# A change to a kernel

A Trainium2 kernel in raw Bass for eight cores. Each change is traced through the code before it is run; then its result is given, and at the end why.

## The inputs

From the reference program:

~~~python
kernel_name = 'mk_prb_d1_jaxref_1024_58c630'
def setup_inputs(seed: int = 0):
    np.random.seed(seed)
    _w = jnp.asarray
    def _L0_attn_setup():
        import math
        import jax, jax.numpy as jnp
        import numpy as np
        N_HEADS = 16
        D_EMBED = 1024
        key = jax.random.key(seed)
        ks = jax.random.split(key, 5)
        b, l, d = (2, 2048, D_EMBED)
        return {'x': jax.random.normal(ks[0], (b, l, d), dtype=jnp.float32), 'w_in': jax.random.normal(ks[1], (3 * d, d), dtype=jnp.float32) * 0.02, 'b_in': jax.random.normal(ks[2], (3 * d,), dtype=jnp.float32) * 0.02, 'w_out': jax.random.normal(ks[3], (d, d), dtype=jnp.float32) * 0.02, 'b_out': jax.random.normal(ks[4], (d,), dtype=jnp.float32) * 0.02}
    _L0_attn_in = _L0_attn_setup()
    def _L0_ffn_setup():
        import jax, jax.numpy as jnp
        import numpy as np
        TOP_K = 2
        key = jax.random.key(seed)
        ks = jax.random.split(key, 6)
        B, T, H, E, F = (2, 2048, 1024, 8, 4096)
        s = 0.02
        return {'hidden_states': jax.random.normal(ks[0], (B, T, H), dtype=jnp.float32), 'router_w': jax.random.normal(ks[1], (E, H), dtype=jnp.float32) * s, 'w1': jax.random.normal(ks[2], (E, F, H), dtype=jnp.float32) * s, 'b1': jax.random.normal(ks[3], (E, F), dtype=jnp.float32) * s, 'w2': jax.random.normal(ks[4], (E, H, F), dtype=jnp.float32) * s, 'b2': jax.random.normal(ks[5], (E, H), dtype=jnp.float32) * s}
    _L0_ffn_in = _L0_ffn_setup()
    _d = {
        "L0_attn_x": _L0_attn_in["x"],
        "L0_attn_w_in": _L0_attn_in["w_in"],
        "L0_attn_b_in": _L0_attn_in["b_in"],
        "L0_attn_w_out": _L0_attn_in["w_out"],
        "L0_attn_b_out": _L0_attn_in["b_out"],
        "L0_ffn_router_w": _L0_ffn_in["router_w"],
        "L0_ffn_w1": _L0_ffn_in["w1"],
        "L0_ffn_b1": _L0_ffn_in["b1"],
        "L0_ffn_w2": _L0_ffn_in["w2"],
        "L0_ffn_b2": _L0_ffn_in["b2"],
    }
    _x0 = _d["L0_attn_x"]
    _d["L0_attn_x"] = jax.random.normal(jax.random.fold_in(jax.random.key(seed), 1), (8, 2048, 1024), dtype=_x0.dtype)
    del _x0
    return _d
~~~

## The kernel

This version passes the check below. Lines that stand in the diff are not repeated here, as marked.

~~~python
import numpy as np
import concourse.bass as bass
import concourse.mybir as mybir
from concourse.bass_utils import run_bass_kernel_spmd
F32 = mybir.dt.float32
BF16 = mybir.dt.bfloat16
AF = mybir.ActivationFunctionType
ALU = mybir.AluOpType
AX = mybir.AxisListType.X
# ... lines 10 to 59 stand in the diff
    d_bvc = nc.dram_tensor("bvc", [128, NFC], F32, kind="ExternalInput").ap()
    d_wo = nc.dram_tensor("wo", [D, D], F32, kind="ExternalInput").ap()
    d_b2b = nc.dram_tensor("b2b", [E + 1, D], F32, kind="ExternalInput").ap()
    d_rout = nc.dram_tensor("rout", [D, E], F32, kind="ExternalInput").ap()
    d_w1 = nc.dram_tensor("w1r", [E, NF1C, 128, NFC, 128], F32, kind="ExternalInput").ap()
    d_b1c = nc.dram_tensor("b1c", [128, NF1C, E], F32, kind="ExternalInput").ap()
    d_w2 = nc.dram_tensor("w2r", [E, NF1C, 128, D], F32, kind="ExternalInput").ap()
    d_iden = nc.dram_tensor("iden", [128, 128], F32, kind="ExternalInput").ap()
    d_out = nc.dram_tensor("out", [T, D], F32, kind="ExternalOutput").ap()
    A = nc.alloc_sbuf_tensor
    xnF = A("xnF", [128, NFC * T], BF16).ap()
    optF = A("optF", [128, NFC * T], BF16).ap()
    vg = A("vg", [128, 32768], BF16).ap()
    scr = A("scr", [128, 8192], F32).ap()
    xsq = scr[:, 6144:7168]
    mixed = scr
    wvw = A("wvw", [128, 8192], BF16).ap()
    w1sl = wvw[:, 0:4096]
    w2sl = wvw[:, 4096:8192]
    wvf_sl = wvw[:, 6144:8192]
    wo_sb = A("wo_sb", [128, NFC * 1024], BF16).ap()
    x_rot = A("x_rot", [128, 2 * 1024], F32).ap()
    xnt = scr[:, 0:2048]
    wmapE = A("wmapE", [16, T], BF16).ap()
    b2b_sb = A("b2b_sb", [16, D], BF16).ap()
    rout_sb = A("rout_sb", [128, NFC * E], BF16).ap()
    b1c_sb = A("b1c_sb", [128, NF1C * E], F32).ap()
    bvc_sb = A("bvc_sb", [128, NFC], F32).ap()
    iden_f = scr[:, 7168:7296]
# ... lines 89 to 98 stand in the diff
    P67 = nc.alloc_psum_tensor("P67", [128, 1024], F32).ap()
# ... lines 100 to 488 stand in the diff
    w_in = np.asarray(inputs["L0_attn_w_in"], np.float32)
    b_in = np.asarray(inputs["L0_attn_b_in"], np.float32)
    w_out = np.asarray(inputs["L0_attn_w_out"], np.float32)
    b_out = np.asarray(inputs["L0_attn_b_out"], np.float32)
    rw = np.asarray(inputs["L0_ffn_router_w"], np.float32)
    w1 = np.asarray(inputs["L0_ffn_w1"], np.float32)
    b1 = np.asarray(inputs["L0_ffn_b1"], np.float32)
    w2 = np.asarray(inputs["L0_ffn_w2"], np.float32)
    b2 = np.asarray(inputs["L0_ffn_b2"], np.float32)
    Ar = w_in.reshape(NH, 192, D)
    wvf2 = Ar[:, 128:192, :].reshape(D, D).T
    wvf = np.ascontiguousarray(
        wvf2.reshape(NFC, 128, NFC, 128).transpose(2, 0, 1, 3))
    bvc = np.ascontiguousarray(
        b_in.reshape(NH, 192)[:, 128:192].reshape(NFC, 128).T)
    wo = np.ascontiguousarray(w_out.T)
    b2b = np.ascontiguousarray(np.concatenate([b2, b_out[None, :]], axis=0))
    rout = np.ascontiguousarray(rw.T)
    w1r = np.ascontiguousarray(
        w1.reshape(E, NF1C, 128, NFC, 128).transpose(0, 1, 4, 3, 2))
    b1c = np.ascontiguousarray(b1.reshape(E, NF1C, 128).transpose(2, 1, 0))
    w2r = np.ascontiguousarray(w2.reshape(E, D, NF1C, 128).transpose(0, 2, 3, 1))
    iden = np.eye(128, dtype=np.float32)
    return dict(wvf=wvf, bvc=bvc, wo=wo, b2b=b2b, rout=rout,
                w1r=w1r, b1c=b1c, w2r=w2r, iden=iden)
def kernel(**inputs):
    x = np.ascontiguousarray(np.asarray(inputs["L0_attn_x"], np.float32))
    w = _prep(inputs)
    if "nc" not in _CACHE:
        _CACHE["nc"] = build_nc()
    nc = _CACHE["nc"]
    in_maps = [dict(x=np.ascontiguousarray(x[c]), **w) for c in range(8)]
    res = run_bass_kernel_spmd(nc, in_maps, core_ids=list(range(8)))
    return np.stack([np.asarray(res.results[c]["out"]) for c in range(8)], axis=0)
~~~

## The check

Each version is built for the chip and then run in the instruction-level simulator with its race detector on. The run must end, and the outputs must be finite and agree with the reference within bounds. A version can fail by a data race, a semaphore race, a deadlock, NaN or inf, wrong values, a read of memory that it has not written, or a refusal by the build. The simulator fills memory that was never written with NaN and refuses most reads of bytes that still belong to an earlier tile. The race detector takes semaphore waits and drains, with what follows from them, as order. Queue order serves between TensorE's matmuls and transposes, except in the row-tile case below; on another engine it does not order a compute instruction's write after an earlier compute instruction's read, whatever the distance. It also counts as data races, when nothing orders them, two engines on one PSUM bank and 32-partition quadrant, reads included; two matmuls from different row tiles of one tiling mode into one bank and quadrant; and two Pool instructions in which different Q7 cores both read or both write the same 16 partitions, the cores being counted from each operand's start partition. A wait on an engine's compute instruction covers its earlier compute instructions. Most reads of SBUF or PSUM bytes last written under another tensor's name are refused, padding included.

## Change 1, to the kernel above

~~~diff
--- before.py
+++ after.py
@@ -10,50 +10,13 @@
 T = 2048
 D = 1024
 NH = 16
-DH = 64
 E = 8
 F = 4096
 NFC = 8
 NF1C = 32
 NTT = 16
 EPS = 1e-5
-ENGINES = ("tensor", "scalar", "vector", "gpsimd", "sync")
-class Plan:
-    def __init__(self, nc):
-        self.nc = nc
-        self.streams = {e: [] for e in ENGINES}
-        self.sem = {}
-        self.cnt = {}
-        self.waited = {e: {} for e in ENGINES}
-    def mksem(self, *names):
-        for n in names:
-            self.sem[n] = self.nc.alloc_semaphore(n)
-            self.cnt[n] = 0
-    def wait(self, eng, name, val=None):
-        v = self.cnt[name] if val is None else val
-        if v <= 0 or self.waited[eng].get(name, -1) >= v:
-            return
-        self.waited[eng][name] = v
-        s = self.sem[name]
-        self.streams[eng].append(lambda En, s=s, v=v: En.wait_ge(s, v))
-    SELF_SEM = {"vector": "dve", "scalar": "act"}
-    def do(self, eng, fn, inc=None, inc_by=1):
-        own = self.SELF_SEM.get(eng)
-        if own is not None:
-            self.wait(eng, own)
-            if inc is None:
-                inc, inc_by = own, 1
-        if inc is None:
-            self.streams[eng].append(fn)
-            return None
-        self.cnt[inc] += inc_by
-        tok = self.cnt[inc]
-        s = self.sem[inc]
-        self.streams[eng].append(
-            lambda En, fn=fn, s=s, n=inc_by: fn(En).then_inc(s, n)
-        )
-        return tok
-def build_nc(phases="ABC", dbg=False):
+def build_nc():
     nc = bass.Bass("TRN2", target_bir_lowering=False)
     d_x = nc.dram_tensor("x", [T, D], F32, kind="ExternalInput").ap()
     d_wvf = nc.dram_tensor("wvf", [NFC, NFC, 128, 128], F32, kind="ExternalInput").ap()
@@ -89,10 +52,7 @@
     wmap_sb = A("wmap_sb", [128, NTT * E], F32).ap()
     st = scr[:, 7904:7920]
     tsc = scr[:, 7872:7904]
-    if dbg:
-        d_dbg_xnF = nc.dram_tensor("dbg_xnF", [128, NFC * T], F32, kind="ExternalOutput").ap()
-        d_dbg_optF = nc.dram_tensor("dbg_optF", [128, NFC * T], F32, kind="ExternalOutput").ap()
-        d_dbg_wmap = nc.dram_tensor("dbg_wmap", [128, NTT * E], F32, kind="ExternalOutput").ap()
+    eps_col = st[:, 15:16]
     P01 = nc.alloc_psum_tensor("P01", [128, 1024], F32).ap()
     P23 = nc.alloc_psum_tensor("P23", [128, 1024], F32).ap()
     P45 = nc.alloc_psum_tensor("P45", [128, 1024], F32).ap()
@@ -100,389 +60,365 @@
     SP = [P01, P23]
     W2B = [P01[:, 0:512], P01[:, 512:1024], P23[:, 0:512], P23[:, 512:1024],
            P45[:, 0:512], P45[:, 512:1024], P67[:, 0:512], P67[:, 512:1024]]
-    p = Plan(nc)
-    p.mksem("pe", "act", "dve", "dx0", "dx1", "dq0", "dq1", "dw1a", "dw1b",
-            "dw2a", "dw2b", "dw2c", "dw2d", "dcst", "dwv", "dwo", "do0", "do1",
-            "ddbg")
-    DX = ("dx0", "dx1")
-    DQ = ("dq0", "dq1")
-    DW1 = ("dw1a", "dw1b")
-    DW2 = ("dw2a", "dw2b", "dw2c", "dw2d")
-    DO = ("do0", "do1")
-    for fn in (
-        lambda g: g.dma_start(iden_f, d_iden),
-        lambda g: g.dma_start(b2b_sb[0:E + 1, :], d_b2b),
-        lambda g: g.dma_start(rout_sb.rearrange("p (c e) -> p c e", c=NFC),
-                              d_rout.rearrange("(c p) e -> p c e", p=128)),
-        lambda g: g.dma_start(bvc_sb, d_bvc),
-        lambda g: g.dma_start(b1c_sb.rearrange("p (c e) -> p c e", c=NF1C), d_b1c),
-    ):
-        p.do("gpsimd", fn, inc="dcst", inc_by=16)
-    n_cst = p.cnt["dcst"]
-    for fc in range(NFC):
-        p.do("gpsimd", lambda g, fc=fc: g.dma_start(
-            wo_sb[:, fc * 1024:(fc + 1) * 1024], d_wo[fc * 128:(fc + 1) * 128, :]),
-            inc="dwo", inc_by=16)
-    p.do("vector", lambda v: v.memset(wmapE, 1.0))
-    p.do("vector", lambda v: v.memset(st[:, 15:16], EPS))
-    eps_col = st[:, 15:16]
-    DO_B = "B" in phases
-    DO_C = "C" in phases
-    tok_vev = {}
-    tok_vproj = {"last": None}
-    pair_last = {0: None, 1: None}
-    def wait_pair(pidx):
-        if pair_last[pidx] is not None:
-            sem, tok = pair_last[pidx]
-            p.wait("tensor", sem, tok)
-    def set_pair(pidx, sem, tok):
-        pair_last[pidx] = (sem, tok)
-    nqv = {0: 0, 1: 0}
-    tok_vpmm = {}
-    def emit_vproj(ts):
-        for vc in range(NFC):
-            idx = 8 * ts + vc
-            pair = SP[idx % 2]
-            sl = vc % 2
-            prev = (ts, vc - 2) if vc >= 2 else ((ts - 1, 6 + vc) if ts >= 1 else None)
-            if prev is not None:
-                p.wait("gpsimd", "pe", tok_vpmm[prev])
-            nqv[sl] += 1
-            p.do("gpsimd", lambda g, vc=vc, sl=sl: g.dma_start(
-                wvf_sl[:, sl * 1024:(sl + 1) * 1024].rearrange(
-                    "p (c n) -> p c n", c=NFC),
-                d_wvf[vc].rearrange("c p n -> p c n")), inc=DQ[sl], inc_by=16)
-            wait_pair(idx % 2)
-            p.wait("tensor", DQ[sl], 16 * nqv[sl])
-            p.wait("tensor", "dve", tok_xnFev[4 * ts + 3])
-            vps = pair[:, 0:512]
-            for fc in range(NFC):
-                tok = p.do("tensor", lambda t, fc=fc, sl=sl, ts=ts, vps=vps:
-                           t.matmul(
-                    vps,
-                    wvf_sl[:, sl * 1024 + fc * 128: sl * 1024 + (fc + 1) * 128],
-                    xnF[:, fc * T + ts * 512: fc * T + (ts + 1) * 512],
-                    start=(fc == 0), stop=(fc == NFC - 1)),
-                    inc=("pe" if fc == NFC - 1 else None))
-            tok_vpmm[(ts, vc)] = tok
-            p.wait("scalar", "pe", tok)
-            tok_vev[idx] = p.do("scalar", lambda s, vc=vc, ts=ts, vps=vps:
-                                s.activation(
-                optF[:, vc * T + ts * 512: vc * T + (ts + 1) * 512],
-                vps, AF.Identity, bias=bvc_sb[:, vc:vc + 1]), inc="act")
-            set_pair(idx % 2, "act", tok_vev[idx])
-    tok_xnt = {}
-    tok_tr = {}
-    tok_xnFev = {}
-    tok_wmapTev = {}
-    tok_vevac = {}
-    tok_vproj = {}
-    nx = {0: 0, 1: 0}
-    def emit_A(tt):
-        par = tt % 2
-        if tt >= 2:
-            p.wait("sync", "dve", tok_xnt[tt - 2])
-        nx[par] += 1
-        p.do("sync", lambda sy, tt=tt, par=par: sy.dma_start(
-            x_rot[:, par * 1024:(par + 1) * 1024], d_x[tt * 128:(tt + 1) * 128, :]),
-            inc=DX[par], inc_by=16)
-        xt = x_rot[:, par * 1024:(par + 1) * 1024]
-        p.wait("vector", DX[par], 16 * nx[par])
-        if tt >= 2:
-            p.wait("vector", "pe", tok_tr[tt - 2])
-        p.do("vector", lambda v, xt=xt: v.reduce_sum(st[:, 0:1], xt, axis=AX))
-        p.do("vector", lambda v: v.tensor_scalar_mul(st[:, 1:2], st[:, 0:1], 1.0 / D))
-        p.do("vector", lambda v, xt=xt: v.tensor_mul(xsq, xt, xt))
-        p.do("vector", lambda v: v.reduce_sum(st[:, 2:3], xsq, axis=AX))
-        p.do("vector", lambda v: v.tensor_scalar_mul(st[:, 3:4], st[:, 2:3], 1.0 / D))
-        tok_var = p.do("vector", lambda v: v.scalar_tensor_tensor(
-            st[:, 4:5], st[:, 1:2], st[:, 1:2], st[:, 3:4], ALU.mult, ALU.subtract),
-            inc="dve")
-        p.wait("scalar", "dve", tok_var)
-        p.do("scalar", lambda s: s.activation(st[:, 5:6], st[:, 4:5], AF.Ln,
-                                              scale=-1.0, bias=eps_col))
-        tok_rstd = p.do("scalar", lambda s: s.activation(st[:, 6:7], st[:, 5:6],
-                                                         AF.Exp, scale=-0.5),
-                        inc="act")
-        xnt_t = xnt[:, par * 1024:(par + 1) * 1024]
-        p.wait("vector", "act", tok_rstd)
-        tok_xnt[tt] = p.do("vector", lambda v, xt=xt, xnt_t=xnt_t: v.tensor_scalar(
-            xnt_t, xt, st[:, 1:2], st[:, 6:7], ALU.subtract, ALU.mult), inc="dve")
-        p.wait("tensor", "dcst", n_cst)
-        p.wait("tensor", "dve", tok_xnt[tt])
-        if tt >= 1:
-            p.wait("tensor", "dve", tok_xnFev[tt - 1])
-        for fc in range(NFC):
-            tok = p.do("tensor", lambda t, fc=fc, xnt_t=xnt_t: t.transpose(
-                P67[:, fc * 128:(fc + 1) * 128], xnt_t[:, fc * 128:(fc + 1) * 128],
-                iden_f), inc=("pe" if fc == NFC - 1 else None))
-        tok_trans = tok
-        tok_tr[tt] = tok_trans
-        p.wait("vector", "pe", tok_trans)
-        tok_xnFev[tt] = p.do("vector", lambda v, tt=tt: v.tensor_copy(
-            xnF.rearrange("p (c t) -> p c t", c=NFC)[:, :, tt * 128:(tt + 1) * 128],
-            P67.rearrange("p (c t) -> p c t", c=NFC)), inc="dve")
-        logit_ps = P45[:, 0:8]
-        if tt >= 1:
-            p.wait("tensor", "dve", tok_wmapTev[tt - 1])
-        p.wait("tensor", "dve", tok_xnFev[tt])
-        for fc in range(NFC):
-            tok = p.do("tensor", lambda t, fc=fc, tt=tt: t.matmul(
-                logit_ps, xnF[:, fc * T + tt * 128: fc * T + (tt + 1) * 128],
-                rout_sb[:, fc * E:(fc + 1) * E],
-                start=(fc == 0), stop=(fc == NFC - 1)),
-                inc=("pe" if fc == NFC - 1 else None))
-        tok_rmm = tok
-        L, m1, L2, m2 = tsc[:, 0:8], tsc[:, 8:16], tsc[:, 16:24], tsc[:, 24:32]
-        p.wait("vector", "pe", tok_rmm)
-        p.do("vector", lambda v, L=L: v.tensor_copy(L, logit_ps))
-        p.do("vector", lambda v, L=L: v.reduce_max(st[:, 7:8], L, axis=AX))
-        p.do("vector", lambda v, L=L, m1=m1: v.tensor_single_scalar(
-            m1, L, st[:, 7:8], ALU.is_equal))
-        p.do("vector", lambda v, L=L, m1=m1, L2=L2: v.scalar_tensor_tensor(
-            L2, m1, -1e9, L, ALU.mult, ALU.add))
-        p.do("vector", lambda v, L2=L2: v.reduce_max(st[:, 8:9], L2, axis=AX))
-        p.do("vector", lambda v, L2=L2, m2=m2: v.tensor_single_scalar(
-            m2, L2, st[:, 8:9], ALU.is_equal))
-        tok_d = p.do("vector", lambda v: v.tensor_sub(st[:, 9:10], st[:, 8:9],
-                                                      st[:, 7:8]), inc="dve")
-        p.wait("scalar", "dve", tok_d)
-        tok_e = p.do("scalar", lambda s: s.activation(st[:, 10:11], st[:, 9:10],
-                                                      AF.Exp), inc="act")
-        p.wait("vector", "act", tok_e)
-        p.do("vector", lambda v: v.tensor_scalar_add(st[:, 11:12], st[:, 10:11], 1.0))
-        p.do("vector", lambda v: v.reciprocal(st[:, 12:13], st[:, 11:12]))
-        p.do("vector", lambda v: v.tensor_mul(st[:, 13:14], st[:, 10:11], st[:, 12:13]))
-        p.do("vector", lambda v, m2=m2: v.tensor_scalar_mul(m2, m2, st[:, 13:14]))
-        wm = wmap_sb[:, tt * E:(tt + 1) * E]
-        tok_wm = p.do("vector", lambda v, m1=m1, m2=m2, wm=wm: v.scalar_tensor_tensor(
-            wm, m1, st[:, 12:13], m2, ALU.mult, ALU.add), inc="dve")
-        wmT_ps = P45[0:E, 128:256]
-        p.wait("tensor", "dve", tok_wm)
-        tok_wt = p.do("tensor", lambda t, wm=wm: t.transpose(wmT_ps, wm, iden_f),
-                      inc="pe")
-        p.wait("vector", "pe", tok_wt)
-        tok_wmapTev[tt] = p.do("vector", lambda v, tt=tt: v.tensor_copy(
-            wmapE[0:E, tt * 128:(tt + 1) * 128], wmT_ps), inc="dve")
-        if DO_B and tt % 4 == 3:
-            emit_vproj(tt // 4)
-    nw1 = {0: 0, 1: 0}
-    nw2 = {0: 0, 1: 0, 2: 0, 3: 0}
-    tok_w1use = {}
-    tok_w2use = {}
-    tok_oev = {}
-    tok_gelu = {}
-    tok_mix = {}
-    tok_fadd = {}
-    nst = {0: 0, 1: 0}
-    last_sweep = [None]
-    tok_w2_reader = {}
-    def emit_h1_group(half, e, g):
-        sl = g % 2
-        if tok_w1use.get(sl) is not None:
-            p.wait("gpsimd", "pe", tok_w1use[sl])
-        nw1[sl] += 1
-        p.do("gpsimd", lambda gg, e=e, g=g, sl=sl: gg.dma_start(
-            w1sl[:, sl * 2048:(sl + 1) * 2048].rearrange(
-                "p (c m) -> p c m", c=2),
-            d_w1[e, 2 * g:2 * g + 2].rearrange("c p f n -> p c (f n)")),
-            inc=DW1[sl], inc_by=16)
-        for f1c in (2 * g, 2 * g + 1):
-            pair = SP[f1c % 2]
-            p.wait("tensor", DW1[sl], 16 * nw1[sl])
-            wait_pair(f1c % 2)
-            if e == 0 and half == 0:
-                p.wait("tensor", "dve", tok_xnFev[7])
-            if tok_w2_reader.get(f1c) is not None:
-                p.wait("tensor", "pe", tok_w2_reader[f1c])
-            for j in range(2):
-                for fc in range(NFC):
-                    tok = p.do("tensor",
-                               lambda t, fc=fc, f1c=f1c, j=j, sl=sl, half=half,
-                               pair=pair: t.matmul(
-                                   pair[:, j * 512:(j + 1) * 512],
-                                   w1sl[:, sl * 2048 + (f1c % 2) * 1024 +
-                                        fc * 128: sl * 2048 + (f1c % 2) * 1024 +
-                                        fc * 128 + 128],
-                                   xnF[:, fc * T + half * 1024 + j * 512:
-                                       fc * T + half * 1024 + (j + 1) * 512],
-                                   start=(fc == 0), stop=(fc == NFC - 1)),
-                               inc=("pe" if (j == 1 and fc == NFC - 1) else None))
-            tok_w1use[sl] = tok
-            p.wait("scalar", "pe", tok)
-            tok_gelu[(half, e, f1c)] = p.do(
-                "scalar", lambda s, f1c=f1c, e=e, pair=pair: s.activation(
-                    vg[:, f1c * 1024:(f1c + 1) * 1024], pair, AF.Gelu,
-                    bias=b1c_sb[:, f1c * E + e: f1c * E + e + 1]), inc="act")
-            set_pair(f1c % 2, "act", tok_gelu[(half, e, f1c)])
-    def emit_h1(half, e):
-        for g in range(NF1C // 2):
-            emit_h1_group(half, e, g)
-    def emit_outproj(half):
-        p.wait("tensor", "dwo", 16 * NFC)
-        for tl in range(8):
-            tt = half * 8 + tl
-            pair = SP[tl % 2]
-            wait_pair(tl % 2)
-            if tl < 2:
-                p.wait("tensor", "act", tok_optF_all)
-            for fc in range(NFC):
-                for j in range(2):
-                    p.do("tensor", lambda t, fc=fc, tt=tt, j=j, pair=pair: t.matmul(
-                        pair[:, j * 512:(j + 1) * 512],
-                        optF[:, fc * T + tt * 128: fc * T + (tt + 1) * 128],
-                        wo_sb[:, fc * 1024 + j * 512: fc * 1024 + (j + 1) * 512],
-                        start=(fc == 0), stop=False))
-            for j in range(2):
-                tok = p.do("tensor", lambda t, tt=tt, j=j, pair=pair: t.matmul(
-                    pair[:, j * 512:(j + 1) * 512],
-                    wmapE[0:E + 1, tt * 128:(tt + 1) * 128],
-                    b2b_sb[0:E + 1, j * 512:(j + 1) * 512],
-                    start=False, stop=True), inc=("pe" if j == 1 else None))
-            p.wait("vector", "pe", tok)
-            tok_oev[(half, tl)] = p.do("vector", lambda v, tl=tl, pair=pair:
-                                       v.tensor_copy(
-                mixed[:, tl * 1024:(tl + 1) * 1024], pair), inc="dve")
-            set_pair(tl % 2, "dve", tok_oev[(half, tl)])
-    def emit_w2(half, e):
-        for hh in range(2):
-            sweep = (half, e, hh)
-            for g in range(NF1C // 2):
-                sl = g % 4
-                if tok_w2use.get(sl) is not None:
-                    p.wait("gpsimd", "pe", tok_w2use[sl])
-                elif DO_B and sl >= 2:
-                    p.wait("gpsimd", "pe", tok_vpmm[(3, 7)])
-                nw2[sl] += 1
-                p.do("gpsimd", lambda gg, e=e, g=g, hh=hh, sl=sl: gg.dma_start(
-                    w2sl[:, sl * 1024:(sl + 1) * 1024].rearrange(
-                        "p (c n) -> p c n", c=2),
-                    d_w2[e, 2 * g:2 * g + 2, :, hh * 512:(hh + 1) * 512].rearrange(
-                        "c p n -> p c n")),
-                    inc=DW2[sl], inc_by=16)
-                for f1c in (2 * g, 2 * g + 1):
-                    p.wait("tensor", DW2[sl], 16 * nw2[sl])
-                    p.wait("tensor", "act", tok_gelu[(half, e, f1c)])
-                    for tl in range(8):
-                        if f1c == 0:
-                            if tl < 4:
-                                wait_pair(tl // 2)
-                            if last_sweep[0] is not None and \
-                                    (last_sweep[0], tl) in tok_mix:
-                                p.wait("tensor", "dve",
-                                       tok_mix[(last_sweep[0], tl)])
-                            if hh == 0 and tl >= 4 and half == 0 and e == 0:
-                                p.wait("tensor", "dve", tok_wmap_all)
-                                p.wait("tensor", "dve", tok_xnF_all)
-                        want_inc = (f1c == NF1C - 1) or (f1c % 2 == 1 and tl == 7)
-                        tok = p.do("tensor",
-                                   lambda t, f1c=f1c, tl=tl, sl=sl, hh=hh:
-                                   t.matmul(
-                                       W2B[tl],
-                                       vg[:, f1c * 1024 + tl * 128:
-                                          f1c * 1024 + (tl + 1) * 128],
-                                       w2sl[:, sl * 1024 + (f1c % 2) * 512:
-                                            sl * 1024 + (f1c % 2) * 512 + 512],
-                                       start=(f1c == 0), stop=(f1c == NF1C - 1)),
-                                   inc=("pe" if want_inc else None))
-                        if f1c == NF1C - 1:
-                            tt = half * 8 + tl
-                            p.wait("vector", "pe", tok)
-                            tok_mix[(sweep, tl)] = p.do(
-                                "vector",
-                                lambda v, tl=tl, hh=hh, tt=tt, e=e:
-                                v.scalar_tensor_tensor(
-                                    mixed[:, tl * 1024 + hh * 512:
-                                          tl * 1024 + hh * 512 + 512],
-                                    W2B[tl],
-                                    wmap_sb[:, tt * E + e: tt * E + e + 1],
-                                    mixed[:, tl * 1024 + hh * 512:
-                                          tl * 1024 + hh * 512 + 512],
-                                    ALU.mult, ALU.add), inc="dve")
-                            if tl < 4:
-                                set_pair(tl // 2, "dve", tok_mix[(sweep, tl)])
-                        tok_w2use[sl] = tok
-                    tok_w2_reader[f1c] = tok
-            last_sweep[0] = sweep
-    def emit_final(half):
-        for tl in range(8):
-            tt = half * 8 + tl
-            par = tt % 2
-            if nst[par] > 0:
-                p.wait("sync", DO[par], 16 * nst[par])
-            p.wait("sync", "dve", tok_xnt[NTT - 2 + par])
-            if tt >= 2 and (tt - 2) in tok_fadd:
-                p.wait("sync", "dve", tok_fadd[tt - 2])
-            nx[par] += 1
-            p.do("sync", lambda sy, tt=tt, par=par: sy.dma_start(
-                x_rot[:, par * 1024:(par + 1) * 1024],
-                d_x[tt * 128:(tt + 1) * 128, :]), inc=DX[par], inc_by=16)
-            p.wait("vector", DX[par], 16 * nx[par])
-            for hh in range(2):
-                p.wait("vector", "dve", tok_mix[((half, E - 1, hh), tl)])
-            tok_fadd[tt] = p.do("vector", lambda v, par=par, tl=tl: v.tensor_add(
-                x_rot[:, par * 1024:(par + 1) * 1024],
-                mixed[:, tl * 1024:(tl + 1) * 1024],
-                x_rot[:, par * 1024:(par + 1) * 1024]), inc="dve")
-            p.wait("sync", "dve", tok_fadd[tt])
-            nst[par] += 1
-            p.do("sync", lambda sy, tt=tt, par=par: sy.dma_start(
-                d_out[tt * 128:(tt + 1) * 128, :],
-                x_rot[:, par * 1024:(par + 1) * 1024]), inc=DO[par], inc_by=16)
-    for tt in range(8):
-        emit_A(tt)
-    for tt in range(8, NTT):
-        if DO_C:
-            emit_h1_group(0, 0, 2 * (tt - 8))
-            emit_h1_group(0, 0, 2 * (tt - 8) + 1)
-        emit_A(tt)
-    tok_xnF_all = tok_xnFev[NTT - 1]
-    tok_wmap_all = tok_wmapTev[NTT - 1]
-    if DO_B:
-        tok_optF_all = tok_vev[8 * 4 - 1]
-    for half in (range(2) if DO_C else []):
-        if half == 1:
-            emit_h1(1, 0)
-        emit_outproj(half)
-        emit_w2(half, 0)
-        for e in range(1, E):
-            emit_h1(half, e)
-            emit_w2(half, e)
-        emit_final(half)
-    if dbg:
-        p.wait("gpsimd", "dve", p.cnt["dve"])
-        p.wait("gpsimd", "act", p.cnt["act"])
-        p.wait("gpsimd", "pe", p.cnt["pe"])
-        dumps = [(d_dbg_wmap, wmap_sb), (d_dbg_xnF, xnF)]
-        if DO_B:
-            dumps.append((d_dbg_optF, optF))
-        for dst, s_ in dumps:
-            p.do("gpsimd", lambda g, dst=dst, s_=s_: g.dma_start(dst, s_),
-                 inc="ddbg", inc_by=16)
-        p.wait("gpsimd", "ddbg", p.cnt["ddbg"])
-    p.wait("sync", DO[0], 16 * nst[0])
-    p.wait("sync", DO[1], 16 * nst[1])
+    sem = nc.alloc_semaphore
+    dma_const = sem("dma_const")
+    dma_wo = sem("dma_wo")
+    dma_x = [sem("dma_x0"), sem("dma_x1")]
+    dma_wv = [sem("dma_wv0"), sem("dma_wv1")]
+    dma_w1 = [sem("dma_w1a"), sem("dma_w1b")]
+    dma_w2 = [sem("dma_w2a"), sem("dma_w2b"), sem("dma_w2c"), sem("dma_w2d")]
+    dma_out = [sem("dma_out0"), sem("dma_out1")]
+    pe_tr = sem("pe_tr")
+    pe_log = sem("pe_log")
+    pe_wt = sem("pe_wt")
+    pe_v = sem("pe_v")
+    pe_h = sem("pe_h")
+    pe_o = sem("pe_o")
+    pe_w2 = sem("pe_w2")
+    pe_w2t = sem("pe_w2t")
+    v_step = sem("v_step")
+    v_var = sem("v_var")
+    v_xnt = sem("v_xnt")
+    v_xnF = sem("v_xnF")
+    v_gap = sem("v_gap")
+    v_wm = sem("v_wm")
+    v_wmT = sem("v_wmT")
+    v_oev = sem("v_oev")
+    v_mix = sem("v_mix")
+    v_fin = sem("v_fin")
+    a_step = sem("a_step")
+    a_rstd = sem("a_rstd")
+    a_exp = sem("a_exp")
+    a_v = sem("a_v")
+    a_gelu = sem("a_gelu")
+    def n_h(half, e, f1c):
+        return (half * E + e) * NF1C + f1c + 1
+    def n_sweep(half, e, hh):
+        return (half * E + e) * 2 + hh
     with nc.Block() as blk:
         @blk.tensor
-        def _(En):
-            for f in p.streams["tensor"]:
-                f(En)
+        def _(t):
+            freed = [None, None]
+            def wait_pair(i):
+                if freed[i] is not None:
+                    t.wait_ge(*freed[i])
+            def vproj(ts):
+                for vc in range(NFC):
+                    idx = 8 * ts + vc
+                    vps = SP[idx % 2][:, 0:512]
+                    wait_pair(idx % 2)
+                    t.wait_ge(dma_wv[vc % 2], 16 * (idx // 2 + 1))
+                    t.wait_ge(v_xnF, 4 * ts + 4)
+                    for fc in range(NFC):
+                        mm = t.matmul(
+                            vps,
+                            wvf_sl[:, (vc % 2) * 1024 + fc * 128:(vc % 2) * 1024 + (fc + 1) * 128],
+                            xnF[:, fc * T + ts * 512:fc * T + (ts + 1) * 512],
+                            start=(fc == 0), stop=(fc == NFC - 1))
+                    mm.then_inc(pe_v, 1)
+                    freed[idx % 2] = (a_v, idx + 1)
+            def route(tt):
+                xnt_t = xnt[:, (tt % 2) * 1024:(tt % 2 + 1) * 1024]
+                t.wait_ge(dma_const, 16 * 5)
+                t.wait_ge(v_xnt, tt + 1)
+                if tt >= 1:
+                    t.wait_ge(v_xnF, tt)
+                for fc in range(NFC):
+                    mm = t.transpose(P67[:, fc * 128:(fc + 1) * 128],
+                                     xnt_t[:, fc * 128:(fc + 1) * 128], iden_f)
+                mm.then_inc(pe_tr, 1)
+                if tt >= 1:
+                    t.wait_ge(v_wmT, tt)
+                t.wait_ge(v_xnF, tt + 1)
+                for fc in range(NFC):
+                    mm = t.matmul(P45[:, 0:8], xnF[:, fc * T + tt * 128:fc * T + (tt + 1) * 128],
+                                  rout_sb[:, fc * E:(fc + 1) * E],
+                                  start=(fc == 0), stop=(fc == NFC - 1))
+                mm.then_inc(pe_log, 1)
+                t.wait_ge(v_wm, tt + 1)
+                t.transpose(P45[0:E, 128:256], wmap_sb[:, tt * E:(tt + 1) * E],
+                            iden_f).then_inc(pe_wt, 1)
+            def h1_group(half, e, g):
+                it = (half * E + e) * 16 + g
+                for f1c in (2 * g, 2 * g + 1):
+                    pair = SP[f1c % 2]
+                    t.wait_ge(dma_w1[g % 2], 16 * (it // 2 + 1))
+                    wait_pair(f1c % 2)
+                    if half == 0 and e == 0:
+                        t.wait_ge(v_xnF, 8)
+                    if half == 1 and e == 0:
+                        t.wait_ge(v_xnF, NTT)
+                    for j in range(2):
+                        for fc in range(NFC):
+                            w0 = (g % 2) * 2048 + (f1c % 2) * 1024 + fc * 128
+                            x0 = fc * T + half * 1024 + j * 512
+                            mm = t.matmul(pair[:, j * 512:(j + 1) * 512],
+                                          w1sl[:, w0:w0 + 128], xnF[:, x0:x0 + 512],
+                                          start=(fc == 0), stop=(fc == NFC - 1))
+                    mm.then_inc(pe_h, 1)
+                    freed[f1c % 2] = (a_gelu, n_h(half, e, f1c))
+            def outproj(half):
+                t.wait_ge(dma_wo, 16 * NFC)
+                t.wait_ge(a_v, 32)
+                t.wait_ge(v_wmT, NTT)
+                for tl in range(8):
+                    tt = half * 8 + tl
+                    pair = SP[tl % 2]
+                    wait_pair(tl % 2)
+                    for fc in range(NFC):
+                        for j in range(2):
+                            t.matmul(pair[:, j * 512:(j + 1) * 512],
+                                     optF[:, fc * T + tt * 128:fc * T + (tt + 1) * 128],
+                                     wo_sb[:, fc * 1024 + j * 512:fc * 1024 + (j + 1) * 512],
+                                     start=(fc == 0), stop=False)
+                    for j in range(2):
+                        mm = t.matmul(pair[:, j * 512:(j + 1) * 512],
+                                      wmapE[0:E + 1, tt * 128:(tt + 1) * 128],
+                                      b2b_sb[0:E + 1, j * 512:(j + 1) * 512],
+                                      start=False, stop=True)
+                    mm.then_inc(pe_o, 1)
+                    freed[tl % 2] = (v_oev, tt + 1)
+            def w2(half, e):
+                for hh in range(2):
+                    sw = n_sweep(half, e, hh)
+                    for g in range(NF1C // 2):
+                        for f1c in (2 * g, 2 * g + 1):
+                            t.wait_ge(dma_w2[g % 4], 16 * (sw * 4 + g // 4 + 1))
+                            t.wait_ge(a_gelu, n_h(half, e, f1c))
+                            for tl in range(8):
+                                if f1c == 0:
+                                    if tl < 4:
+                                        wait_pair(tl // 2)
+                                    if sw > 0:
+                                        t.wait_ge(v_mix, (sw - 1) * 8 + tl + 1)
+                                mm = t.matmul(
+                                    W2B[tl],
+                                    vg[:, f1c * 1024 + tl * 128:f1c * 1024 + (tl + 1) * 128],
+                                    w2sl[:, (g % 4) * 1024 + (f1c % 2) * 512:
+                                         (g % 4) * 1024 + (f1c % 2) * 512 + 512],
+                                    start=(f1c == 0), stop=(f1c == NF1C - 1))
+                                if f1c == NF1C - 1:
+                                    mm.then_inc(pe_w2t, 1)
+                                elif tl == 7 and f1c % 2 == 1:
+                                    mm.then_inc(pe_w2, 1)
+                    freed[0] = (v_mix, sw * 8 + 2)
+                    freed[1] = (v_mix, sw * 8 + 4)
+            for tt in range(NTT):
+                if tt >= 8:
+                    h1_group(0, 0, 2 * (tt - 8))
+                    h1_group(0, 0, 2 * (tt - 8) + 1)
+                route(tt)
+                if tt % 4 == 3:
+                    vproj(tt // 4)
+            for half in range(2):
+                if half == 1:
+                    for g in range(16):
+                        h1_group(1, 0, g)
+                outproj(half)
+                w2(half, 0)
+                for e in range(1, E):
+                    for g in range(16):
+                        h1_group(half, e, g)
+                    w2(half, e)
         @blk.scalar
-        def _(En):
-            for f in p.streams["scalar"]:
-                f(En)
+        def _(s):
+            def gelu(half, e, f1c):
+                n = n_h(half, e, f1c)
+                s.wait_ge(pe_h, n)
+                if n > NF1C:
+                    prev = (n - 1) // NF1C - 1
+                    if f1c >= NF1C - 2:
+                        s.wait_ge(pe_w2t, (prev * 2 + 2) * 8)
+                    else:
+                        s.wait_ge(pe_w2, (prev * 2 + 1) * 15 + f1c // 2 + 1)
+                s.activation(vg[:, f1c * 1024:(f1c + 1) * 1024], SP[f1c % 2], AF.Gelu,
+                             bias=b1c_sb[:, f1c * E + e:f1c * E + e + 1]).then_inc(a_gelu, 1)
+            for tt in range(NTT):
+                if tt >= 8:
+                    for f1c in range(4 * (tt - 8), 4 * (tt - 8) + 4):
+                        gelu(0, 0, f1c)
+                s.wait_ge(v_var, tt + 1)
+                s.activation(st[:, 5:6], st[:, 4:5], AF.Ln, scale=-1.0,
+                             bias=eps_col).then_inc(a_step, 1)
+                s.wait_ge(a_step, tt + 1)
+                s.activation(st[:, 6:7], st[:, 5:6], AF.Exp, scale=-0.5).then_inc(a_rstd, 1)
+                s.wait_ge(v_gap, tt + 1)
+                s.activation(st[:, 10:11], st[:, 9:10], AF.Exp).then_inc(a_exp, 1)
+                if tt % 4 == 3:
+                    ts = tt // 4
+                    for vc in range(NFC):
+                        idx = 8 * ts + vc
+                        s.wait_ge(pe_v, idx + 1)
+                        s.activation(optF[:, vc * T + ts * 512:vc * T + (ts + 1) * 512],
+                                     SP[idx % 2][:, 0:512], AF.Identity,
+                                     bias=bvc_sb[:, vc:vc + 1]).then_inc(a_v, 1)
+            for half in range(2):
+                for e in range(E):
+                    if half == 0 and e == 0:
+                        continue
+                    for f1c in range(NF1C):
+                        gelu(half, e, f1c)
         @blk.vector
-        def _(En):
-            for f in p.streams["vector"]:
-                f(En)
+        def _(v):
+            steps = [0]
+            def step(ins):
+                steps[0] += 1
+                ins.then_inc(v_step, 1)
+                v.wait_ge(v_step, steps[0])
+            step(v.memset(wmapE, 1.0))
+            step(v.memset(eps_col, EPS))
+            L, m1, L2, m2 = tsc[:, 0:8], tsc[:, 8:16], tsc[:, 16:24], tsc[:, 24:32]
+            for tt in range(NTT):
+                xt = x_rot[:, (tt % 2) * 1024:(tt % 2 + 1) * 1024]
+                xnt_t = xnt[:, (tt % 2) * 1024:(tt % 2 + 1) * 1024]
+                v.wait_ge(dma_x[tt % 2], 16 * (tt // 2 + 1))
+                step(v.reduce_sum(st[:, 0:1], xt, axis=AX))
+                step(v.tensor_scalar_mul(st[:, 1:2], st[:, 0:1], 1.0 / D))
+                step(v.tensor_mul(xsq, xt, xt))
+                step(v.reduce_sum(st[:, 2:3], xsq, axis=AX))
+                step(v.tensor_scalar_mul(st[:, 3:4], st[:, 2:3], 1.0 / D))
+                v.scalar_tensor_tensor(st[:, 4:5], st[:, 1:2], st[:, 1:2], st[:, 3:4],
+                                       ALU.mult, ALU.subtract).then_inc(v_var, 1)
+                if tt >= 2:
+                    v.wait_ge(pe_tr, tt - 1)
+                v.wait_ge(a_rstd, tt + 1)
+                v.tensor_scalar(xnt_t, xt, st[:, 1:2], st[:, 6:7], ALU.subtract,
+                                ALU.mult).then_inc(v_xnt, 1)
+                v.wait_ge(pe_tr, tt + 1)
+                v.tensor_copy(
+                    xnF.rearrange("p (c t) -> p c t", c=NFC)[:, :, tt * 128:(tt + 1) * 128],
+                    P67.rearrange("p (c t) -> p c t", c=NFC)).then_inc(v_xnF, 1)
+                v.wait_ge(pe_log, tt + 1)
+                step(v.tensor_copy(L, P45[:, 0:8]))
+                step(v.reduce_max(st[:, 7:8], L, axis=AX))
+                step(v.tensor_single_scalar(m1, L, st[:, 7:8], ALU.is_equal))
+                step(v.scalar_tensor_tensor(L2, m1, -1e9, L, ALU.mult, ALU.add))
+                step(v.reduce_max(st[:, 8:9], L2, axis=AX))
+                step(v.tensor_single_scalar(m2, L2, st[:, 8:9], ALU.is_equal))
+                v.tensor_sub(st[:, 9:10], st[:, 8:9], st[:, 7:8]).then_inc(v_gap, 1)
+                v.wait_ge(a_exp, tt + 1)
+                step(v.tensor_scalar_add(st[:, 11:12], st[:, 10:11], 1.0))
+                step(v.reciprocal(st[:, 12:13], st[:, 11:12]))
+                step(v.tensor_mul(st[:, 13:14], st[:, 10:11], st[:, 12:13]))
+                step(v.tensor_scalar_mul(m2, m2, st[:, 13:14]))
+                v.scalar_tensor_tensor(wmap_sb[:, tt * E:(tt + 1) * E], m1, st[:, 12:13], m2,
+                                       ALU.mult, ALU.add).then_inc(v_wm, 1)
+                v.wait_ge(pe_wt, tt + 1)
+                v.tensor_copy(wmapE[0:E, tt * 128:(tt + 1) * 128],
+                              P45[0:E, 128:256]).then_inc(v_wmT, 1)
+            for half in range(2):
+                for tl in range(8):
+                    if half == 1:
+                        v.wait_ge(v_fin, tl + 1)
+                    else:
+                        v.wait_ge(v_wmT, NTT)
+                    v.wait_ge(pe_o, half * 8 + tl + 1)
+                    v.tensor_copy(mixed[:, tl * 1024:(tl + 1) * 1024],
+                                  SP[tl % 2]).then_inc(v_oev, 1)
+                v.wait_ge(v_oev, half * 8 + 8)
+                for e in range(E):
+                    for hh in range(2):
+                        sw = n_sweep(half, e, hh)
+                        for tl in range(8):
+                            m = mixed[:, tl * 1024 + hh * 512:tl * 1024 + hh * 512 + 512]
+                            tt = half * 8 + tl
+                            v.wait_ge(pe_w2t, sw * 8 + tl + 1)
+                            if e > 0:
+                                v.wait_ge(v_mix, (sw - 2) * 8 + tl + 1)
+                            v.scalar_tensor_tensor(
+                                m, W2B[tl], wmap_sb[:, tt * E + e:tt * E + e + 1], m,
+                                ALU.mult, ALU.add).then_inc(v_mix, 1)
+                last = n_sweep(half, E - 1, 1)
+                for tl in range(8):
+                    tt = half * 8 + tl
+                    par = tt % 2
+                    xr = x_rot[:, par * 1024:(par + 1) * 1024]
+                    v.wait_ge(dma_x[par], 16 * (8 + tt // 2 + 1))
+                    v.wait_ge(v_mix, last * 8 + tl + 1)
+                    v.tensor_add(xr, mixed[:, tl * 1024:(tl + 1) * 1024],
+                                 xr).then_inc(v_fin, 1)
         @blk.gpsimd
-        def _(En):
-            for f in p.streams["gpsimd"]:
-                f(En)
+        def _(g):
+            g.dma_start(iden_f, d_iden).then_inc(dma_const, 16)
+            g.dma_start(b2b_sb[0:E + 1, :], d_b2b).then_inc(dma_const, 16)
+            g.dma_start(rout_sb.rearrange("p (c e) -> p c e", c=NFC),
+                        d_rout.rearrange("(c p) e -> p c e", p=128)).then_inc(dma_const, 16)
+            g.dma_start(bvc_sb, d_bvc).then_inc(dma_const, 16)
+            g.dma_start(b1c_sb.rearrange("p (c e) -> p c e", c=NF1C),
+                        d_b1c).then_inc(dma_const, 16)
+            for fc in range(NFC):
+                g.dma_start(wo_sb[:, fc * 1024:(fc + 1) * 1024],
+                            d_wo[fc * 128:(fc + 1) * 128, :]).then_inc(dma_wo, 16)
+            def load_wv(idx):
+                vc = idx % NFC
+                if idx >= 2:
+                    g.wait_ge(pe_v, idx - 1)
+                g.dma_start(wvf_sl[:, (vc % 2) * 1024:(vc % 2 + 1) * 1024].rearrange(
+                    "p (c n) -> p c n", c=NFC),
+                    d_wvf[vc].rearrange("c p n -> p c n")).then_inc(dma_wv[vc % 2], 16)
+            def load_w1(half, e, gr):
+                it = (half * E + e) * 16 + gr
+                if it >= 2:
+                    g.wait_ge(pe_h, 2 * (it - 1))
+                g.dma_start(w1sl[:, (gr % 2) * 2048:(gr % 2 + 1) * 2048].rearrange(
+                    "p (c m) -> p c m", c=2),
+                    d_w1[e, 2 * gr:2 * gr + 2].rearrange("c p f n -> p c (f n)")).then_inc(
+                        dma_w1[gr % 2], 16)
+            def load_w2(half, e):
+                for hh in range(2):
+                    sw = n_sweep(half, e, hh)
+                    for gr in range(16):
+                        if sw == 0 and gr == 0:
+                            g.wait_ge(pe_v, 32)
+                        if gr >= 4:
+                            g.wait_ge(pe_w2, sw * 15 + gr - 3)
+                        elif sw > 0 and gr < 3:
+                            g.wait_ge(pe_w2, (sw - 1) * 15 + 13 + gr)
+                        elif sw > 0:
+                            g.wait_ge(pe_w2t, sw * 8)
+                        g.dma_start(w2sl[:, (gr % 4) * 1024:(gr % 4 + 1) * 1024].rearrange(
+                            "p (c n) -> p c n", c=2),
+                            d_w2[e, 2 * gr:2 * gr + 2, :, hh * 512:(hh + 1) * 512].rearrange(
+                                "c p n -> p c n")).then_inc(dma_w2[gr % 4], 16)
+            for tt in range(NTT):
+                if tt >= 8:
+                    load_w1(0, 0, 2 * (tt - 8))
+                    load_w1(0, 0, 2 * (tt - 8) + 1)
+                if tt % 4 == 3:
+                    for vc in range(NFC):
+                        load_wv(8 * (tt // 4) + vc)
+            for half in range(2):
+                if half == 1:
+                    for gr in range(16):
+                        load_w1(1, 0, gr)
+                load_w2(half, 0)
+                for e in range(1, E):
+                    for gr in range(16):
+                        load_w1(half, e, gr)
+                    load_w2(half, e)
         @blk.sync
-        def _(En):
-            for f in p.streams["sync"]:
-                f(En)
+        def _(sy):
+            for tt in range(NTT):
+                if tt >= 2:
+                    sy.wait_ge(v_xnt, tt - 1)
+                sy.dma_start(x_rot[:, (tt % 2) * 1024:(tt % 2 + 1) * 1024],
+                             d_x[tt * 128:(tt + 1) * 128, :]).then_inc(dma_x[tt % 2], 16)
+            for tt in range(NTT):
+                par = tt % 2
+                xr = x_rot[:, par * 1024:(par + 1) * 1024]
+                if tt >= 2:
+                    sy.wait_ge(dma_out[par], 16 * (tt // 2))
+                else:
+                    sy.wait_ge(v_xnt, NTT - 1 + par)
+                sy.dma_start(xr, d_x[tt * 128:(tt + 1) * 128, :]).then_inc(dma_x[par], 16)
+                if tt % 2 == 1:
+                    for u in (tt - 1, tt):
+                        sy.wait_ge(v_fin, u + 1)
+                        sy.dma_start(d_out[u * 128:(u + 1) * 128, :],
+                                     x_rot[:, (u % 2) * 1024:(u % 2 + 1) * 1024]).then_inc(
+                                         dma_out[u % 2], 16)
+            sy.wait_ge(dma_out[0], 16 * 8)
+            sy.wait_ge(dma_out[1], 16 * 8)
     return nc
 _CACHE = {}
 def _prep(inputs):
~~~

### Trace

1. Hunks in order.
 - Hunk 1 drops `DH`, `ENGINES`, class `Plan` and the arguments of `build_nc`.
 - Hunk 2 drops the debug tensors and moves `eps_col = st[:, 15:16]` up.
 - Hunk 3 replaces the five generated streams and the shared semaphores pe/act/dve with hand-written engine blocks and about 37 named semaphores. SBUF and PSUM layout is unchanged. Every wait number is new, and the automatic self-wait of vector and scalar is gone.

2. Names. `build_nc()` is called without arguments, and printed `_prep` uses NH, NFC, E, NF1C, D but not `DH`. The new blocks use names defined in `build_nc` or their own block. Instructions and operands match the removed ones, so legality of operands does not move. About 37 semaphores is below the 256 on the core, of which some are reserved.

3. Vector self-order in phase A, with `step` gone from some instructions. Which are not self-waited?
 - `v_var` reads st1, st3. Vector waits `a_rstd, tt+1` next, and scalar waited `v_var, tt+1`, so this is covered before st3 is rewritten.
 - `v_xnt` reads st1, st6. The wait `pe_tr, tt+1` follows, and PE waited `v_xnt, tt+1`.
 - `v_xnF` is covered through `pe_log, tt+1`.
 - `v_gap` reads st7, st8; `a_exp, tt+1` covers it.
 - `v_wm` reads m1, st12, m2; `pe_wt, tt+1` covers it.
 - `v_wmT` writes fresh columns of wmapE, after a stepped memset.
 Every read in this chain of an earlier vector result lies behind a step or such a round trip.

4. Scalar self-order. Ln writes st5, and `a_step, tt+1` is waited before Exp reads it. Could Ln of tt+1 overwrite st5 while Exp of tt reads it? Ln waits `v_var, tt+2`, issued by vector after `a_rstd, tt+1`: ordered. st6 is read by vector's `v_xnt` instruction, which precedes the next `v_var`. st10 is read by stepped instructions before the next `v_gap`. eps_col is stepped before the first `v_var`.

5. x_rot and xnt in phase A. At tt=2 sync waits `v_xnt, 1`, so tile 0 was consumed; at tt=15 it waits 14. Vector waits 16 at tt=0 and 128 at tt=15 on the parity semaphore: eight loads each. Only one load per semaphore is in flight, since the next waits on a consumer that waited for the previous. xnt slot reuse waits `pe_tr, tt-1`, the transposes of tt-2.

6. PSUM in `route`. Transposes into P67 wait `v_xnF, tt`, the previous evacuation. Logits into P45 wait `v_wmT, tt`, which also covers the copy to L. The wmap transpose into the same bank waits `v_wm, tt+1`, after L's copy. No vector read and PE write meet in banks 4, 6 or 7.

7. P01 and P23 are tracked by `freed`. vproj idx 0 uses pair 0 and sets `(a_v, 1)`; idx 2 waits it. At tt=8 group 0's f1c 0 waits `(a_v, 15)`, from idx 14, and f1c 1 waits `(a_v, 16)`. At tt=11 vproj idx 16 waits the a_gelu value of f1c 14, the last even chunk. Scalar's order (four gelus, route work, eight vproj evacuations) matches PE's, so counts name the right instructions.

8. wvw loads. `load_wv` idx 2 waits `pe_v, 1`, idx 31 waits 30: use idx-2 ended. PE waits `16 * (idx // 2 + 1)`. `load_w1` it=2 waits `pe_h, 2`; it=255 waits 508, end of group 253. w2sl slots 2 and 3 overlap wvf_sl; does the first w2 load wait? `if sw == 0 and gr == 0: g.wait_ge(pe_v, 32)` closes that.

9. w2 counts. pe_w2 rises for groups 0 to 14, fifteen a sweep; f1c 31 gives eight pe_w2t. Sweep 0, gr=4 waits 1 (group 0 ended); gr=15 waits 12 (group 11). Sweep 1, gr=0 waits 13, group 12; gr=2 waits 15, group 14; gr=3 waits `pe_w2t, 8`. Last sweep 31: gr=0 waits 463 = 30*15+13. PE waits `16 * (sw * 4 + g // 4 + 1)`, 16 first and 2048 last; four loads a slot a sweep agree.

10. vg reuse. For half 0, e=1, f1c 0, n=33 and prev=0: `pe_w2` at 15+1 means second-sweep group 0 is done. f1c 30 waits `pe_w2t, 16`. At n=512, prev=14, it waits 240 = 30*8, the end of sweep 29. Correct.

11. PSUM in w2. Sweep 0, tl<4: freed is `(v_oev, 7)` and `(v_oev, 8)`. Banks 4, 6 and 7 were last read in route, and outproj waits `v_wmT, NTT`, which covers the earlier vector reads. Later sweeps wait `v_mix, (sw-1)*8+tl+1` per bank, plus the gelu value for banks 0 to 3. After a sweep, pair 0 is freed at sw*8+2 and pair 1 at sw*8+4, matching W2B[1] and W2B[3].

12. `mixed` is scr, over xnt, xsq, iden, tsc and st. Half 0's first copy waits `v_wmT, 16` and `pe_o`. PE's transposes are earlier in its queue; scalar's last st access was covered by `a_exp, 16`. Vector waits `v_oev, half*8+8` before accumulating. For e=1, hh=0 the wait (sw-2)*8+tl+1 names the same slice. The final add waits `v_mix, last*8+tl+1`, covering both halves. Half 1's copy waits `v_fin, tl+1`.

13. Final loads. tt=0 waits `v_xnt, 15`, tt=1 waits 16, tt=2 waits `dma_out[0], 16`. Vector waits `16 * (8 + tt // 2 + 1)`: 144 first, 256 last. Stores wait v_fin u+1. Could the pairing of loads stop progress? Load 2 needs only store 0, itself waiting v_fin 1, which needs load 0. The last waits are 128 on each output semaphore, eight stores each.

14. Constants. Were the removed waits replaced for scalar's bvc_sb and b1c_sb? PE waits all five loads (80) in route(0), before any pe_v or pe_h, so both scalar reads follow. `dma_wo` waits its full 128. h1 waits v_xnF 8 for the first half of tokens and 16 for the second; optF waits `a_v, 32`.

15. Deadlock. Gpsimd's load order equals PE's consumption order. Each load waits only on earlier PE work; PE waits only on scalar and vector work that follows earlier PE instructions. No cycle appears.

16. Forecast: a pass. The riskiest new access is vector's overwriting of scr by `mixed` without the automatic self-wait; `v.wait_ge(v_wmT, NTT)` with the earlier `a_exp` and pe waits closes it. What remains is the chance of a miscounted value overlooked among the many semaphores.

Verdict before the run: it passes the check (chance of passing: 91 in 100).

### Result

The version passed the check. It also gave the right result on a Trainium2 chip.

## Why change 1 passed

A near version deadlocked:

~~~text
DeadlockException: Deadlock detected!
simulate(): machine quiescent with 5 timeline(s) still parked — deadlock:
  Core 0: PE waits for ACT, ACT waits for PE.
  Core 0: PE is stuck at I-2759 (EventSemaphore, just before kernel.py:194): a_gelu (Sem136) is 62 and must be >= 63. ACT I-21287 (Activation, kernel.py:236) would add 1, but comes 2 instructions after I-21285, where ACT is stuck; 449 more instructions would add to it.
  Core 0: ACT is stuck at I-21285 (EventSemaphore, just before kernel.py:236): pe_w2 (Sem120) is 30 and must be >= 31. PE I-2788 (Matmult, kernel.py:194) would add 1, but comes 29 instructions after I-2759, where PE is stuck; 449 more instructions would add to it.
[cut]
~~~

From that version to this one:

~~~diff
--- before.py
+++ after.py
@@ -228,10 +228,8 @@
                 if n > NF1C:
                     prev = (n - 1) // NF1C - 1
-                    if f1c == NF1C - 1:
+                    if f1c >= NF1C - 2:
                         s.wait_ge(pe_w2t, (prev * 2 + 2) * 8)
                     else:
                         s.wait_ge(pe_w2, (prev * 2 + 1) * 15 + f1c // 2 + 1)
-                        if f1c == NF1C - 2:
-                            s.wait_ge(pe_w2t, (prev * 2 + 2) * 8)
                 s.activation(vg[:, f1c * 1024:(f1c + 1) * 1024], SP[f1c % 2], AF.Gelu,
                              bias=b1c_sb[:, f1c * E + e:f1c * E + e + 1]).then_inc(a_gelu, 1)
~~~

The version holds where scalar overwrites `vg`: `gelu` must wait until the previous expert's second sweep has read the chunk. In `w2`, `pe_w2` rises at `tl == 7 and f1c % 2 == 1`, except that `f1c == NF1C - 1` goes to `pe_w2t`. The code's rule is therefore 15 `pe_w2` counts a sweep, for groups 0 to 14. Group 15 holds chunks 30 and 31 and has no `pe_w2` count, so `if f1c >= NF1C - 2:` sends both to `pe_w2t`, 16 for prev = 0.

The near version kept chunk 30 on `pe_w2`: 1*15 + 15 + 1 = 31, with 30 counts after two sweeps. The message shows exactly that: `pe_w2` "is 30 and must be >= 31". The 31st count belongs to group 0 of sweep 2. PE is stuck on `a_gelu` 63, which is `n_h(0, 1, 30)`, the gelu that scalar is holding. The PE wait is `wait_pair(0)` at sweep 2's first chunk, since `freed[0]` is then `(a_gelu, 63)`; chunk 30's own wait in `w2` comes only after the matmuls that bring `pe_w2` to 45. The extra `pe_w2t` wait in that version could not help, because it left the impossible one in place. In the passing version the largest `pe_w2` wait for prev = 0 is chunk 29's, 15 + 15 = 30.

The trace in hindsight. The forecast was right. Steps 9 and 10 decided it: fifteen counts a sweep, and chunk 30 on `pe_w2t, 16`.

Four steps contain false words.
- Step 1, "Every wait number is new": the DMA counts keep their old values, such as `16 * NFC` for the wo loads and 80 for the constants.
- Step 11, "Later sweeps wait ... plus the gelu value for banks 0 to 3": for hh = 1 the pair wait is on `v_mix`, and for sweep 16 on `v_oev` (15 and 16).
- Step 13, "Load 2 needs only store 0": sync also issues store 1, after `v_fin` 2, before load 2.
- Step 15, "PE waits only on scalar and vector work": PE also waits on `dma_const`, `dma_wv`, `dma_w1`, `dma_wo` and `dma_w2`, and `v_xnt` 1 follows no PE instruction. Nor does gpsimd's load order quite equal PE's consumption order: the `wo_sb` loads come before the `wvf_sl` and `w1sl` loads, but `outproj` reads them later.

The result bears out step 15's conclusion that there is no cycle. No step rested on left-out lines.

To carry over. When a shared semaphore is split by hand so that the last item of a loop counts on another one, recount the increments per sweep and check the largest value each waiter asks for, above all for chunks in the group whose count was moved.
